# A change to a kernel

A Trainium2 kernel in Tile for eight cores. Each change is traced through the code before it is run; then its result is given, and at the end why.

## The inputs

From the reference program:

~~~python
kernel_name = 'mk_recurrent_d1_jaxref_r8_7f5f96'
_drawn_inputs = setup_float32
def setup_float32(seed: int=0):
    np.random.seed(seed)
    _w = jnp.asarray
    def _L0_attn_setup():
        import jax, jax.numpy as jnp
        import numpy as np
        B, L, DM, H, N = (4, 512, 256, 32, 128)
        HD = DM // H
        key = jax.random.key(0)
        ks = jax.random.split(key, 6)
        x = jax.random.normal(ks[0], (B, L, DM), dtype=jnp.float32)
        Wx = jax.random.normal(ks[1], (DM, 2 * N + H), dtype=jnp.float32) * 0.02
        Wg = jax.random.normal(ks[2], (DM, DM), dtype=jnp.float32) * 0.02
        bg = jnp.zeros((DM,), dtype=jnp.float32)
        Wo = jax.random.normal(ks[3], (DM, DM), dtype=jnp.float32) * 0.02
        A = -1.0 + 0.1 * jax.random.normal(ks[4], (H, N), dtype=jnp.float32)
        Dp = jnp.ones((H,), dtype=jnp.float32)
        return {'x': x, 'Wx': Wx, 'Wg': Wg, 'bg': bg, 'Wo': Wo, 'A': A, 'Dp': Dp}
    _L0_attn_in = _L0_attn_setup()
    def _L0_ffn_setup():
        import jax, jax.numpy as jnp
        import numpy as np
        B, S, D_IN, D_OUT = (4, 256, 256, 256)
        EPS = 1e-10
        key = jax.random.key(0)
        kx, kw, kb = jax.random.split(key, 3)
        x = jax.random.normal(kx, (B, S, D_IN), dtype=jnp.float32)
        weight = jax.random.normal(kw, (D_OUT, D_IN), dtype=jnp.float32) * 0.02
        bias = jax.random.normal(kb, (D_OUT,), dtype=jnp.float32) * 0.02
        return {'x': x, 'weight': weight, 'bias': bias}
    _L0_ffn_in = _L0_ffn_setup()
    _d = {'L0_attn_x': _L0_attn_in['x'], 'L0_attn_Wx': _L0_attn_in['Wx'], 'L0_attn_Wg': _L0_attn_in['Wg'], 'L0_attn_bg': _L0_attn_in['bg'], 'L0_attn_Wo': _L0_attn_in['Wo'], 'L0_attn_A': _L0_attn_in['A'], 'L0_attn_Dp': _L0_attn_in['Dp'], 'L0_ffn_weight': _L0_ffn_in['weight'], 'L0_ffn_bias': _L0_ffn_in['bias']}
    _x0 = _d['L0_attn_x']
    _d['L0_attn_x'] = jax.random.normal(jax.random.fold_in(jax.random.key(0), 1), (2, 2048, 256), dtype=_x0.dtype)
    del _x0
    return _d
def setup_float32(seed=0):
    import zlib
    import numpy as np
    out = dict(_drawn_inputs(seed))
    spreads = {'L0_attn_bg': (0.0, 2.0), 'L0_attn_Dp': (1.0, 0.6)}
    factors = {'L0_attn_Wg': 4.275, 'L0_attn_A': 200.0, 'L0_ffn_bias': 7.047}
    for name, (base, spread) in spreads.items():
        noise = np.random.default_rng([zlib.crc32(name.encode()), seed]).standard_normal(out[name].shape)
        drawn = base * np.exp(spread * noise) if base else spread * noise
        out[name] = jnp.asarray(drawn.astype(out[name].dtype))
    for name, factor in factors.items():
        out[name] = (out[name] * factor).astype(out[name].dtype)
    return out
def setup_inputs():
    return {k: jnp.asarray(v).astype(jnp.bfloat16) for k, v in setup_float32(0).items()}
~~~

## The kernel

This version passes the check below. Lines that stand in the diff are not repeated here, as marked.

~~~python
# ... lines 1 to 231 stand in the diff
~~~

## The check

Each version is built for the chip and then run in the instruction-level simulator with its race detector on. The run must end, and the outputs must be finite and agree with the reference within bounds. A version can fail by a data race, a semaphore race, a deadlock, NaN or inf, wrong values, a read of memory that it has not written, or a refusal by the build. The simulator fills memory that was never written with NaN and refuses most reads of bytes that still belong to an earlier tile. Tile gives a tile its slot at its first write; tiles of one tag take their slots in the order in which the code first writes them, while other ready work may be reordered; a deadlock over slots is found when the kernel is built.

## Change 1, to the kernel above

~~~diff
--- before.py
+++ after.py
@@ -1,231 +1,429 @@
+import functools
 import concourse.bass as bass
 import concourse.tile as tile
 from concourse import mybir
 from concourse.masks import make_identity
-from concourse.kernels.custom_comms.mesh import tile_mesh_allgather_device, tile_mesh_alltoall_device
+from concourse.libnrt import PhysicalAddress, get_dma_mask_from_physical, logical_to_physical_core_id
+from concourse.kernels.custom_comms.operand import DstId, remote_transfer
 BF = mybir.dt.bfloat16
 F32 = mybir.dt.float32
 ALU = mybir.AluOpType
 ACT = mybir.ActivationFunctionType
 AX = mybir.AxisListType
+ENG = mybir.EngineType
 GROUPS = [list(range(8))]
+PHASES = [(0, 6), (6, 12), (12, 16)]
 def input_shard_spec():
     return {
         "L0_attn_x": ("core_a", None, None),
         "L0_attn_A": (("core_b", "hbm"), None),
     }
+@functools.cache
+def chip_plan(parity):
+    phys = [logical_to_physical_core_id(lg, parity, trn_type="TRN2") for lg in range(128)]
+    progs = {}
+    for lg, ps in enumerate(phys):
+        base = lg - lg % 8
+        progs[ps] = (lg % 8, tuple(phys[base:base + 8]))
+    return progs
+def engines(ps, pd, taken, n):
+    free = get_dma_mask_from_physical(ps, pd) & ~taken
+    mine = [e for e in range(16) if free >> e & 1][:n]
+    assert len(mine) == n
+    return sum(1 << e for e in mine)
 def kernel(tc, ins, outs):
     nc = tc.nc
     x, Wx, Wg, bg = ins["L0_attn_x"], ins["L0_attn_Wx"], ins["L0_attn_Wg"], ins["L0_attn_bg"]
     Wo, A, Dp = ins["L0_attn_Wo"], ins["L0_attn_A"], ins["L0_attn_Dp"]
     Wf, bf = ins["L0_ffn_weight"], ins["L0_ffn_bias"]
     out = outs[0]
-    T = 512
-    NC = 2048 // T
-    pid = nc.sync.partition_id()
-    q = pid % 4
-    b4 = nc.tensor.partition_id() // 4 * 4
+    q = nc.sync.partition_id() % 4
+    NT0 = PHASES[0][1]
+    def arms():
+        for arm in tc.SwitchCoreId([ENG.Pool], n=256):
+            ps = arm.pa.phys
+            rank, peers = chip_plan(arm.node_id_4 & 1)[ps]
+            yield ps, rank, peers
+    def xfer(pd, mask, sem, src, dst):
+        pa = PhysicalAddress.from_phys(pd)
+        return remote_transfer(dst_ids=[DstId(rid=pa.rid, pnc=pa.pnc)], dma_engine_mask=mask,
+                               remote_sem=sem.sem, src=src, dst=dst)
+    def group_send(cc, sem, src_of, dst_of):
+        for ps, rank, peers in arms():
+            taken, ts = 0, []
+            base = rank - rank % 4
+            for j in range(4):
+                m = engines(ps, peers[base + j], taken, 4)
+                taken |= m
+                ts.append(xfer(peers[base + j], m, sem, src_of(j), dst_of(rank % 4)))
+            cc.remote_dma_fused(ts)
+    def root_send(cc, sem, src, dst_of, acquire):
+        for ps, rank, peers in arms():
+            cc.remote_dma_fused([xfer(peers[0], engines(ps, peers[0], 0, 8), sem, src, dst_of(rank))])
+            if rank == 0:
+                cc.wait_inc(sem, 64, acquire=[acquire])
     with (
         tc.sbuf_pool(name="const", bufs=1) as cp,
         tc.sbuf_pool(name="work", bufs=2) as wp,
+        tc.sbuf_pool(name="ln", bufs=4) as lp,
         tc.sbuf_pool(name="a", bufs=3) as ap_,
         tc.psum_pool(name="pz", bufs=2) as pz,
         tc.psum_pool(name="py", bufs=1) as py,
         tc.psum_pool(name="pm", bufs=3) as pm,
     ):
-        xs = x[0, :, :]
-        xa = cp.tile([128, 16, 256], BF, name="xa")
-        xv = xs.rearrange("(t p) d -> p t d", p=128)
-        for c in range(4):
-            nc.sync.dma_start(out=xa[:, 4 * c:4 * c + 4, :], in_=xv[:, 4 * c:4 * c + 4, :])
-        wx = cp.tile([128, 2, 288], BF, name="wx")
-        nc.scalar.dma_start(out=wx[:], in_=Wx[:, :].rearrange("(k p) n -> p k n", p=128))
-        wdb = cp.tile([128, 2, 8], BF, name="wdb")
-        nc.sync.dma_start(out=wdb[:], in_=Wx[:, bass.ds(q * 8 + 256, 8)].rearrange("(k p) n -> p k n", p=128))
-        acol_bf = cp.tile([8, 128], BF, name="acol_bf")
-        nc.scalar.dma_start(out=acol_bf[:], in_=A[:, :])
-        xo = cp.tile([128, 4, 256], BF, name="xo")
-        for c in range(4):
-            nc.sync.dma_start(out=xo[:, c, :], in_=xs[bass.ds(q * 128 + c * 512, 128), :])
-        wg = cp.tile([128, 2, 256], BF, name="wg")
-        nc.scalar.dma_start(out=wg[:], in_=Wg[:, :].rearrange("(k p) n -> p k n", p=128))
-        wo = cp.tile([128, 2, 256], BF, name="wo")
-        nc.scalar.dma_start(out=wo[:], in_=Wo[:, :].rearrange("(k p) n -> p k n", p=128))
-        wf = cp.tile([128, 2, 256], BF, name="wf")
-        nc.scalar.dma_start(out=wf[:], in_=Wf[:, :].rearrange("(k p) n -> p k n", p=128))
-        bgc = cp.tile([128, 2], BF, name="bgc")
-        nc.gpsimd.dma_start(out=bgc[:], in_=bg[:].rearrange("(k p) -> p k", p=128))
-        bfr = cp.tile([1, 256], BF, name="bfr")
-        nc.scalar.dma_start(out=bfr[:], in_=bf[:].rearrange("(o n) -> o n", o=1))
-        dph = cp.tile([8, 4], BF, name="dph")
-        nc.gpsimd.dma_start(out=dph[:], in_=Dp[:].rearrange("(s j) -> j s", s=4))
-        ident = cp.tile([128, 128], BF, name="ident")
-        make_identity(nc, ident[:])
-        oh = cp.tile([128, 8, 8], BF, name="oh")
-        nc.vector.memset(oh[:], 0.0)
-        for h in range(8):
-            nc.vector.memset(oh[:, h, h:h + 1], 1.0)
-        ex = cp.tile([8, 4, 256], BF, name="ex")
-        nc.gpsimd.memset(ex[:], 1.0)
-        nc.gpsimd.affine_select(out=ex[:], in_=ex[:], compare_op=ALU.is_ge, fill=0.0, base=0,
-                                pattern=[[-64, 4], [1, 256]], channel_multiplier=-8)
-        nc.gpsimd.affine_select(out=ex[:], in_=ex[:], compare_op=ALU.is_ge, fill=0.0, base=7,
-                                pattern=[[64, 4], [-1, 256]], channel_multiplier=8)
-        ones_r = cp.tile([1, 128], BF, name="ones_r")
-        nc.vector.memset(ones_r[:], 1.0)
-        ones_f = cp.tile([128, 128], F32, name="ones_f")
-        nc.vector.memset(ones_f[:], 1.0)
-        acol = cp.tile([128, 8], F32, name="acol")
-        pt = pm.tile([128, 8], BF, name="m")
-        nc.tensor.transpose(pt[:], acol_bf[:], ident[:8, :8])
-        nc.vector.tensor_copy(acol[:], pt[:])
-        wh = cp.tile([128, 2, 8, 128], BF, name="wh")
-        for k in range(2):
-            nc.vector.tensor_tensor(
-                out=wh[:, k], in0=wx[:, k, 0:128].unsqueeze(1).to_broadcast([128, 8, 128]),
-                in1=wdb[:, k, :].unsqueeze(2).to_broadcast([128, 8, 128]), op=ALU.add)
-        xnT = cp.tile([128, 2, 2048], BF, name="xnT")
-        xoT = cp.tile([128, 2, 512], BF, name="xoT")
-        eps = cp.tile([128, 1], F32, name="eps")
-        nc.vector.memset(eps[:], 1e-5)
-        def norm(src, nt, dstT):
-            st = wp.tile([128, 4, 6], F32, name="st")
-            mv = wp.tile([128, 4, 2], F32, name="mv")
-            for t in range(nt):
-                nc.vector.bn_stats(out=st[:, t, :], in_=src[:, t, :])
-                nc.vector.bn_aggr(out=mv[:, t, :], in_=st[:, t, :])
-            rs = wp.tile([128, 4], F32, name="rs")
-            nc.scalar.activation(rs[:, :nt], mv[:, :nt, 1], ACT.Sqrt, bias=eps[:], scale=1.0)
-            nc.vector.reciprocal(rs[:, :nt], rs[:, :nt])
-            for t in range(nt):
-                xh = wp.tile([128, 256], BF, name="xh")
-                nc.vector.tensor_scalar(out=xh[:], in0=src[:, t, :], scalar1=mv[:, t, 0:1], scalar2=rs[:, t:t + 1],
-                                        op0=ALU.subtract, op1=ALU.mult)
+        xg = cp.tile([128, 4, 3, 2, 128], BF, name="xg")
+        yin0 = cp.tile([32, 3, 128], BF, name="yin0")
+        yin1 = cp.tile([32, 1, 128], BF, name="yin1")
+        ev0 = cp.tile([128, 8, 3, 256], BF, name="ev0")
+        ev1 = cp.tile([128, 8, 1, 256], BF, name="ev1")
+        with (
+            tc.collective(replica_groups=GROUPS, sems=5,
+                          shared_outs=[xg[:], yin0[:], yin1[:], ev0[:], ev1[:]]) as cc,
+            tc.manual_schedule(engines={ENG.PE, ENG.Activation, ENG.DVE, ENG.Pool, ENG.SP}),
+        ):
+            xs = x[0, :, :]
+            xa = cp.tile([128, NT0, 256], BF, name="xa")
+            xv = xs.rearrange("(t p) d -> p t d", p=128)
+            wx = cp.tile([128, 2, 288], BF, name="wx")
+            wdb = cp.tile([128, 2, 8], BF, name="wdb")
+            acol_bf = cp.tile([8, 128], BF, name="acol_bf")
+            xo = cp.tile([128, 4, 256], BF, name="xo")
+            wg = cp.tile([128, 2, 256], BF, name="wg")
+            wo = cp.tile([128, 2, 256], BF, name="wo")
+            wf = cp.tile([128, 2, 256], BF, name="wf")
+            bgc = cp.tile([128, 2], BF, name="bgc")
+            bfr = cp.tile([1, 256], BF, name="bfr")
+            dpr = cp.tile([32, 1], BF, name="dpr")
+            nc.scalar.dma_start(out=xa[:, 0:2, :], in_=xv[:, 0:2, :])
+            nc.scalar.dma_start(out=wx[:], in_=Wx[:, :].rearrange("(k p) n -> p k n", p=128))
+            nc.sync.dma_start(out=wdb[:], in_=Wx[:, bass.ds(q * 8 + 256, 8)].rearrange("(k p) n -> p k n", p=128))
+            nc.scalar.dma_start(out=xa[:, 2:NT0, :], in_=xv[:, 2:NT0, :])
+            nc.scalar.dma_start(out=acol_bf[:], in_=A[:, :])
+            nc.sync.dma_start(out=xo[:], in_=xs.rearrange("(c s p) d -> s p c d", s=4, p=128)[bass.ds(q, 1)]
+                              .rearrange("o p c d -> (o p) c d"))
+            nc.sync.dma_start(out=wg[:], in_=Wg[:, :].rearrange("(k p) n -> p k n", p=128))
+            nc.sync.dma_start(out=wo[:], in_=Wo[:, :].rearrange("(k p) n -> p k n", p=128))
+            nc.sync.dma_start(out=wf[:], in_=Wf[:, :].rearrange("(k p) n -> p k n", p=128))
+            nc.sync.dma_start(out=bgc[:], in_=bg[:].rearrange("(k p) -> p k", p=128))
+            nc.sync.dma_start(out=bfr[:], in_=bf[:].rearrange("(o n) -> o n", o=1))
+            nc.sync.dma_start(out=dpr[:], in_=Dp[:].rearrange("(s o) -> s o", o=1))
+            ident = cp.tile([128, 128], BF, name="ident")
+            make_identity(nc, ident[:])
+            junk = cp.tile([128, 512], BF, name="junk")
+            nc.vector.memset(junk[:], 0.0)
+            ones_r = cp.tile([1, 128], BF, name="ones_r")
+            nc.vector.memset(ones_r[:], 1.0)
+            ones_f = cp.tile([128, 128], F32, name="ones_f")
+            nc.vector.memset(ones_f[:], 1.0)
+            mhalf = cp.tile([128, 2], F32, name="mhalf")
+            nc.vector.memset(mhalf[:], -0.5)
+            for _ in range(8):
+                pj = pm.tile([128, 512], F32, name="m")
+                nc.tensor.matmul(pj[:], lhsT=junk[:, 0:128], rhs=junk[:], start=True, stop=True)
+            se = cp.tile([128, 8], BF, name="se")
+            msk = cp.tile([128, 16], BF, name="msk")
+            with nc.allow_low_precision("sums of one 1 and zeros"):
+                nc.vector.tensor_reduce(out=se[:], in_=ident[:].rearrange("p (t h) -> p h t", h=8), axis=AX.X, op=ALU.add)
+                nc.vector.tensor_reduce(out=msk[:], in_=ident[:].rearrange("p (t h) -> p t h", h=8), axis=AX.X, op=ALU.add)
+            def ln_stats(srcs):
+                n = len(srcs)
+                st = lp.tile([128, 2, 6], F32, name="st")
+                mv = lp.tile([128, 2, 2], F32, name="mv")
+                rs = lp.tile([128, 2], F32, name="rs")
+                for i, s in enumerate(srcs):
+                    nc.vector.bn_stats(out=st[:, i, :], in_=s)
+                for i in range(n):
+                    nc.vector.bn_aggr(out=mv[:, i, :], in_=st[:, i, :])
+                nc.vector.tensor_scalar(out=rs[:, :n], in0=mv[:, :n, 1], scalar1=1e-5, scalar2=None, op0=ALU.add)
+                nc.gpsimd.tensor_tensor(out=rs[:, :n], in0=rs[:, :n], in1=mhalf[:, :n], op=ALU.pow)
+                return srcs, mv, rs
+            def ln_norm(stats):
+                pts = []
+                for i, s in enumerate(stats[0]):
+                    _, mv, rs = stats
+                    xh = lp.tile([128, 256], BF, name="xh")
+                    nc.vector.tensor_scalar(out=xh[:], in0=s, scalar1=mv[:, i, 0:1], scalar2=rs[:, i:i + 1],
+                                            op0=ALU.subtract, op1=ALU.mult)
+                    pt = pm.tile([128, 2, 128], BF, name="m")
+                    for k in range(2):
+                        nc.tensor.transpose(pt[:, k, :], xh[:, 128 * k:128 * k + 128], ident[:])
+                    pts.append(pt)
+                return pts
+            def ln_evac(pts, dsts):
+                for pt, dst in zip(pts, dsts):
+                    nc.vector.tensor_copy(dst, pt[:])
+            x0T = cp.tile([128, NT0, 2, 128], BF, name="x0T")
+            xoT = cp.tile([128, 4, 2, 128], BF, name="xoT")
+            def xt(t, n, k):
+                if t + n <= NT0:
+                    return x0T[:, t:t + n, k, :]
+                c, s = t // 4, t % 4
+                assert s + n <= 4 and t >= NT0
+                return xg[:, s:s + n, c - 1, k, :]
+            wh = cp.tile([128, 2, 8, 128], BF, name="wh")
+            def wh_add(eng, k, h0, h1):
+                eng.tensor_tensor(out=wh[:, k, h0:h1], in0=wx[:, k, 0:128].unsqueeze(1).to_broadcast([128, h1 - h0, 128]),
+                                  in1=wdb[:, k, h0:h1].unsqueeze(2).to_broadcast([128, h1 - h0, 128]), op=ALU.add)
+            dT = [None] * 3
+            d2T = [None] * 3
+            hsT = [None] * 3
+            for p, (lo, hi) in enumerate(PHASES):
+                n = (hi - lo) * 128
+                dT[p] = cp.tile([128, 8, n], BF, name=f"d{p}")
+                d2T[p] = cp.tile([128, 8, n], BF, name=f"dd{p}")
+                hsT[p] = cp.tile([128, n, 8], BF, name=f"hs{p}")
+            def z0(t):
+                z = pz.tile([128, 8, 128], F32, name="z")
+                for h in range(8):
+                    for k in range(2):
+                        nc.tensor.matmul(z[:, h, :], lhsT=wh[:, k, h, :], rhs=x0T[:, t, k, :], start=(k == 0), stop=(k == 1))
+                nc.scalar.activation(dT[0][:, :, 128 * t:128 * t + 128], z[:], ACT.Softplus)
+            def pair(t):
+                return ln_stats([xa[:, t, :], xa[:, t + 1, :]])
+            def sq0(t):
+                dd = dT[0][:, :, 128 * t:128 * t + 128]
+                nc.gpsimd.tensor_tensor(out=d2T[0][:, :, 128 * t:128 * t + 128], in0=dd, in1=dd, op=ALU.mult)
+            s0 = pair(0)
+            s2 = pair(2)
+            pts = ln_norm(s0)
+            wh_add(nc.gpsimd, 1, 0, 4)
+            wh_add(nc.vector, 0, 0, 8)
+            ln_evac(pts, [x0T[:, 0], x0T[:, 1]])
+            wh_add(nc.vector, 1, 4, 8)
+            z0(0)
+            z0(1)
+            pts = ln_norm(s2)
+            s4 = pair(4)
+            ln_evac(pts, [x0T[:, 2], x0T[:, 3]])
+            pts = ln_norm(s4)
+            z0(2)
+            z0(3)
+            ln_evac(pts, [x0T[:, 4], x0T[:, 5]])
+            sq0(0)
+            so12 = ln_stats([xo[:, 1, :], xo[:, 2, :]])
+            so30 = ln_stats([xo[:, 3, :], xo[:, 0, :]])
+            sq0(1)
+            z0(4)
+            z0(5)
+            acol = cp.tile([128, 8], F32, name="acol")
+            pt = pm.tile([128, 8], BF, name="m")
+            nc.tensor.transpose(pt[:], acol_bf[:], ident[:8, :8])
+            nc.vector.tensor_copy(acol[:], pt[:])
+            cT = cp.tile([128, 2048], BF, name="cT")
+            def c_proj(t, n):
+                pc = pm.tile([128, 512], F32, name="m")
+                for k in range(2):
+                    nc.tensor.matmul(pc[:, :128 * n], lhsT=wx[:, k, 128:256], rhs=xt(t, n, k), start=(k == 0), stop=(k == 1))
+                nc.scalar.activation(cT[:, 128 * t:128 * t + 128 * n], pc[:, :128 * n], ACT.Copy)
+            def expo(p, h):
+                n = (PHASES[p][1] - PHASES[p][0]) * 128
+                a = ap_.tile([128, 768], F32, name="a")
+                nc.scalar.activation(a[:, :n], dT[p][:, h, :], ACT.Exp, scale=acol[:, h:h + 1])
+                return a
+            def scan(p, h, a):
+                n = (PHASES[p][1] - PHASES[p][0]) * 128
+                init = 0.0 if p == 0 else hsT[p - 1][:, hsT[p - 1].shape[1] - 1, h:h + 1]
+                nc.vector.tensor_tensor_scan(out=hsT[p][:, :, h], data0=a[:, :n], data1=d2T[p][:, h, :], initial=init,
+                                             op0=ALU.mult, op1=ALU.add)
+            def sq(eng, p, h, lo, hi):
+                dd = dT[p][:, h, lo:hi]
+                eng.tensor_tensor(out=d2T[p][:, h, lo:hi], in0=dd, in1=dd, op=ALU.mult)
+            yT = cp.tile([8, 4, 4, 128], BF, name="yT")
+            def y_groups(p, t, n):
+                lo = PHASES[p][0]
+                pyc = py.tile([128, 512], F32, name="yc")
+                for g in range(8 * n):
+                    o = (t - lo) * 128 + 16 * g
+                    nc.tensor.matmul(pyc[:, 16 * g:16 * g + 16], lhsT=hsT[p][:, o:o + 16, :].rearrange("p t h -> p (t h)"),
+                                     rhs=cT[:, 128 * t + 16 * g:128 * t + 16 * g + 16], start=True, stop=True)
+                return pyc
+            def y_sum(pyc, t, n):
+                ym = wp.tile([128, 512], BF, name="ym")
+                nc.vector.tensor_tensor(out=ym[:, :128 * n].rearrange("p (g t) -> p g t", t=16),
+                                        in0=pyc[:, :128 * n].rearrange("p (g t) -> p g t", t=16),
+                                        in1=msk[:].unsqueeze(1).to_broadcast([128, 8 * n, 16]), op=ALU.mult)
+                ys = pm.tile([8, 512], F32, name="m")
+                nc.tensor.matmul(ys[:, :128 * n], lhsT=se[:], rhs=ym[:, :128 * n], start=True, stop=True)
+                s = t % 4
+                nc.scalar.activation(yT[:, s:s + n, t // 4, :], ys[:, :128 * n].rearrange("p (s l) -> p s l", l=128), ACT.Copy)
+            avs = [expo(0, 0), expo(0, 1)]
+            pts = ln_norm(so12)
+            ln_evac(pts, [xoT[:, 1], xoT[:, 2]])
+            sq(nc.vector, 0, 0, 256, 768)
+            pts = ln_norm(so30)
+            scan(0, 0, avs[0])
+            ln_evac(pts, [xoT[:, 3], xoT[:, 0]])
+            sq(nc.vector, 0, 1, 256, 768)
+            for h in range(3, 8):
+                sq(nc.gpsimd, 0, h, 256, 768)
+                if h == 4:
+                    group_send(cc, cc.sems[0], lambda j: xoT[:, 1:4].rearrange("p c k l -> p (c k l)"),
+                               lambda r: xg[:, r].rearrange("p c k l -> p (c k l)"))
+            cc.wait_inc(cc.sems[0], 16, acquire=[xg[:]])
+            scan(0, 1, avs[1])
+            sq(nc.vector, 0, 2, 256, 768)
+            for h in range(2, 8):
+                scan(0, h, expo(0, h))
+            c_proj(0, 4)
+            c_proj(4, 2)
+            def soft(p):
+                lo, hi = PHASES[p]
+                for hh in range(2):
+                    for t in range(lo, hi, 2):
+                        z = pz.tile([128, 4, 256], F32, name="z")
+                        for i in range(4):
+                            for k in range(2):
+                                nc.tensor.matmul(z[:, i, :], lhsT=wh[:, k, 4 * hh + i, :], rhs=xt(t, 2, k),
+                                                 start=(k == 0), stop=(k == 1))
+                        o = (t - lo) * 128
+                        nc.scalar.activation(dT[p][:, 4 * hh:4 * hh + 4, o:o + 256], z[:], ACT.Softplus)
+            soft(1)
+            n1 = (PHASES[1][1] - PHASES[1][0]) * 128
+            for h in range(8):
+                sq(nc.gpsimd, 1, h, 0, n1)
+            pyc = y_groups(0, 0, 4)
+            for h in range(8):
+                scan(1, h, expo(1, h))
+                if h == 0:
+                    y_sum(pyc, 0, 4)
+                    pyc = y_groups(0, 4, 2)
+                if h == 2:
+                    y_sum(pyc, 4, 2)
+            c_proj(6, 2)
+            c_proj(8, 4)
+            red = cp.tile([128, 1], F32, name="red")
+            sc = cp.tile([128, 4], F32, name="sc")
+            shalf = cp.tile([128, 1], F32, name="shalf")
+            rsc = cp.tile([128, 1], F32, name="rsc")
+            wtn = cp.tile([128, 2, 256], BF, name="wtn")
+            wtm = cp.tile([128, 2, 256], BF, name="wtm")
+            wtT = cp.tile([128, 2, 256], BF, name="wtT")
+            bq = cp.tile([1, 256], F32, name="bq")
+            bhi = cp.tile([1, 256], BF, name="bhi")
+            blo = cp.tile([1, 256], BF, name="blo")
+            bgh = cp.tile([128, 2], F32, name="bgh")
+            ex = cp.tile([32, 256], BF, name="ex")
+            dg = cp.tile([128, 2, 128], BF, name="dg")
+            dpc = cp.tile([128, 2], F32, name="dpc")
+            gT = cp.tile([128, 4, 2, 128], BF, name="gT")
+            g = cp.tile([128, 4, 256], BF, name="g")
+            ob = cp.tile([128, 4, 256], BF, name="ob")
+            soft(2)
+            n2 = (PHASES[2][1] - PHASES[2][0]) * 128
+            for h in range(3):
+                sq(nc.gpsimd, 2, h, 0, n2)
+            nc.gpsimd.memset(ex[:], 1.0)
+            nc.gpsimd.affine_select(out=ex[:], in_=ex[:], compare_op=ALU.is_ge, fill=0.0, base=0,
+                                    pattern=[[1, 256]], channel_multiplier=-8)
+            nc.gpsimd.affine_select(out=ex[:], in_=ex[:], compare_op=ALU.is_ge, fill=0.0, base=7,
+                                    pattern=[[-1, 256]], channel_multiplier=8)
+            for h in range(3, 8):
+                sq(nc.gpsimd, 2, h, 0, n2)
+            nc.vector.tensor_reduce(out=red[:], in_=wf[:].rearrange("p k n -> p (k n)"), axis=AX.X, op=ALU.add,
+                                    apply_absolute_value=True)
+            psc = pm.tile([128, 1], F32, name="m")
+            nc.tensor.matmul(psc[:], lhsT=ones_f[:], rhs=red[:], start=True, stop=True)
+            scan(2, 0, expo(2, 0))
+            nc.vector.tensor_scalar(out=sc[:, 0:1], in0=psc[:], scalar1=1.0 / 65536, scalar2=None, op0=ALU.mult)
+            nc.vector.tensor_scalar(out=sc[:, 1:2], in0=sc[:, 0:1], scalar1=1e-10, scalar2=0.5, op0=ALU.add, op1=ALU.mult)
+            nc.vector.tensor_scalar(out=sc[:, 2:3], in0=sc[:, 1:2], scalar1=-1.0, scalar2=None, op0=ALU.mult)
+            nc.vector.tensor_scalar(out=sc[:, 3:4], in0=sc[:, 0:1], scalar1=0.25, scalar2=None, op0=ALU.mult)
+            nc.vector.tensor_scalar(out=shalf[:], in0=sc[:, 0:1], scalar1=0.5, scalar2=None, op0=ALU.mult)
+            nc.vector.reciprocal(rsc[:], sc[:, 0:1])
+            nc.vector.tensor_scalar(out=wtn[:], in0=wf[:], scalar1=sc[:, 1:2], scalar2=None, op0=ALU.is_gt)
+            nc.vector.tensor_scalar(out=wtm[:], in0=wf[:], scalar1=sc[:, 2:3], scalar2=None, op0=ALU.is_lt)
+            nc.vector.tensor_tensor(out=wtn[:], in0=wtn[:], in1=wtm[:], op=ALU.subtract)
+            nc.vector.tensor_scalar(out=bq[:], in0=bfr[:], scalar1=rsc[0:1, :], scalar2=None, op0=ALU.mult)
+            nc.vector.tensor_copy(bhi[:], bq[:])
+            nc.vector.tensor_tensor(out=blo[:], in0=bq[:], in1=bhi[:], op=ALU.subtract)
+            nc.vector.tensor_scalar(out=bgh[:], in0=bgc[:], scalar1=0.5, scalar2=None, op0=ALU.mult)
+            pyc = y_groups(1, 6, 2)
+            y_sum(pyc, 6, 2)
+            pyc = y_groups(1, 8, 4)
+            scan(2, 1, expo(2, 1))
+            y_sum(pyc, 8, 4)
+            group_send(cc, cc.sems[1], lambda j: yT[:, j, 0:3, :].rearrange("p c l -> p (c l)"),
+                       lambda r: yin0[8 * r:8 * r + 8].rearrange("p c l -> p (c l)"))
+            cc.wait_inc(cc.sems[1], 16, acquire=[yin0[:]])
+            pwt = []
+            for ki in range(2):
                 ptt = pm.tile([128, 2, 128], BF, name="m")
+                for ko in range(2):
+                    nc.tensor.transpose(ptt[:, ko, :], wtn[:, ko, 128 * ki:128 * ki + 128], ident[:])
+                pwt.append(ptt)
+            pd = pm.tile([128, 2], F32, name="m")
+            for k in range(2):
+                nc.tensor.matmul(pd[:, k:k + 1], lhsT=ex[:, 128 * k:128 * k + 128], rhs=dpr[:], start=True, stop=True)
+            scan(2, 2, expo(2, 2))
+            for ki in range(2):
+                nc.vector.tensor_copy(wtT[:, ki, :], pwt[ki][:].rearrange("p k n -> p (k n)"))
+            nc.vector.tensor_copy(dpc[:], pd[:])
+            for k in range(2):
+                nc.vector.tensor_scalar(out=dg[:, k, :], in0=ident[:], scalar1=dpc[:, k:k + 1], scalar2=None, op0=ALU.mult)
+            avs = [expo(2, h) for h in range(3, 6)]
+            scan(2, 3, avs[0])
+            avs += [expo(2, 6)]
+            scan(2, 4, avs[1])
+            avs += [expo(2, 7)]
+            c_proj(12, 4)
+            for m in range(2):
+                pg = pm.tile([128, 512], F32, name="m")
                 for k in range(2):
-                    nc.tensor.transpose(ptt[:, k, :], xh[:, 128 * k:128 * k + 128], ident[:])
-                nc.vector.tensor_copy(dstT[:, :, 128 * t:128 * t + 128], ptt[:])
-        for c in range(4):
-            norm(xa[:, 4 * c:4 * c + 4, :], 4, xnT[:, :, 512 * c:512 * c + 512])
-        norm(xo[:], 4, xoT[:])
-        cT = cp.tile([128, 2048], BF, name="cT")
-        for c in range(4):
-            pc = pm.tile([128, 512], F32, name="m")
-            for k in range(2):
-                nc.tensor.matmul(pc[:], lhsT=wx[:, k, 128:256], rhs=xnT[:, k, 512 * c:512 * c + 512],
-                                 start=(k == 0), stop=(k == 1))
-            nc.vector.tensor_copy(cT[:, 512 * c:512 * c + 512], pc[:])
-        red = cp.tile([128, 1], F32, name="red")
-        nc.vector.tensor_reduce(out=red[:], in_=wf[:].rearrange("p k n -> p (k n)"), axis=AX.X, op=ALU.add,
-                                apply_absolute_value=True)
-        psc = pm.tile([128, 1], F32, name="m")
-        nc.tensor.matmul(psc[:], lhsT=ones_f[:], rhs=red[:], start=True, stop=True)
-        sc = cp.tile([128, 4], F32, name="sc")
-        nc.vector.tensor_scalar(out=sc[:, 0:1], in0=psc[:], scalar1=1.0 / 65536, scalar2=None, op0=ALU.mult)
-        nc.vector.tensor_scalar(out=sc[:, 1:2], in0=sc[:, 0:1], scalar1=1e-10, scalar2=0.5, op0=ALU.add, op1=ALU.mult)
-        nc.vector.tensor_scalar(out=sc[:, 2:3], in0=sc[:, 1:2], scalar1=-1.0, scalar2=None, op0=ALU.mult)
-        nc.vector.tensor_scalar(out=sc[:, 3:4], in0=sc[:, 0:1], scalar1=0.25, scalar2=None, op0=ALU.mult)
-        shalf = cp.tile([128, 1], F32, name="shalf")
-        nc.vector.tensor_scalar(out=shalf[:], in0=sc[:, 0:1], scalar1=0.5, scalar2=None, op0=ALU.mult)
-        rsc = cp.tile([128, 1], F32, name="rsc")
-        nc.vector.reciprocal(rsc[:], sc[:, 0:1])
-        wtn = cp.tile([128, 2, 256], BF, name="wtn")
-        wtm = cp.tile([128, 2, 256], BF, name="wtm")
-        nc.vector.tensor_scalar(out=wtn[:], in0=wf[:], scalar1=sc[:, 1:2], scalar2=None, op0=ALU.is_gt)
-        nc.vector.tensor_scalar(out=wtm[:], in0=wf[:], scalar1=sc[:, 2:3], scalar2=None, op0=ALU.is_lt)
-        nc.vector.tensor_tensor(out=wtn[:], in0=wtn[:], in1=wtm[:], op=ALU.subtract)
-        wtT = cp.tile([128, 2, 256], BF, name="wtT")
-        for ki in range(2):
-            ptt = pm.tile([128, 2, 128], BF, name="m")
-            for ko in range(2):
-                nc.tensor.transpose(ptt[:, ko, :], wtn[:, ko, 128 * ki:128 * ki + 128], ident[:])
-            nc.vector.tensor_copy(wtT[:, ki, :], ptt[:].rearrange("p k n -> p (k n)"))
-        bq = cp.tile([1, 256], F32, name="bq")
-        nc.vector.tensor_scalar(out=bq[:], in0=bfr[:], scalar1=rsc[0:1, :], scalar2=None, op0=ALU.mult)
-        bhi = cp.tile([1, 256], BF, name="bhi")
-        nc.vector.tensor_copy(bhi[:], bq[:])
-        blo = cp.tile([1, 256], BF, name="blo")
-        nc.vector.tensor_tensor(out=blo[:], in0=bq[:], in1=bhi[:], op=ALU.subtract)
-        bgh = cp.tile([128, 2], F32, name="bgh")
-        nc.vector.tensor_scalar(out=bgh[:], in0=bgc[:], scalar1=0.5, scalar2=None, op0=ALU.mult)
-        dg = cp.tile([128, 2, 128], BF, name="dg")
-        pd = pm.tile([128, 2], F32, name="m")
-        for k in range(2):
-            for s in range(4):
-                nc.tensor.matmul(pd[:, k:k + 1], lhsT=ex[:, s, 128 * k:128 * k + 128], rhs=dph[:, s:s + 1],
-                                 start=(s == 0), stop=(s == 3))
-        dpc = cp.tile([128, 2], F32, name="dpc")
-        nc.vector.tensor_copy(dpc[:], pd[:])
-        for k in range(2):
-            nc.vector.tensor_scalar(out=dg[:, k, :], in0=ident[:], scalar1=dpc[:, k:k + 1], scalar2=None, op0=ALU.mult)
-        gT = cp.tile([128, 2, 512], BF, name="gT")
-        for m in range(2):
-            pg = pm.tile([128, 512], F32, name="m")
-            for k in range(2):
-                nc.tensor.matmul(pg[:], lhsT=wg[:, k, 128 * m:128 * m + 128], rhs=xoT[:, k, :], start=(k == 0), stop=(k == 1))
-            nc.scalar.activation(gT[:, m, :], pg[:], ACT.Tanh, bias=bgh[:, m:m + 1], scale=0.5)
-        g = cp.tile([128, 4, 256], BF, name="g")
-        for c in range(4):
-            pf = pm.tile([128, 256], F32, name="m")
-            for k in range(2):
-                nc.tensor.matmul(pf[:], lhsT=xoT[:, k, 128 * c:128 * c + 128], rhs=wtT[:, k, :], start=(k == 0), stop=False)
-            nc.tensor.matmul(pf[:], lhsT=ones_r[:], rhs=bhi[:], start=False, stop=False)
-            nc.tensor.matmul(pf[:], lhsT=ones_r[:], rhs=blo[:], start=False, stop=True)
-            th = wp.tile([128, 256], F32, name="th")
-            nc.scalar.activation(th[:], pf[:], ACT.Tanh, scale=shalf[:])
-            nc.vector.scalar_tensor_tensor(out=g[:, c, :], in0=th[:], scalar=1.0, in1=pf[:], op0=ALU.add, op1=ALU.mult)
-        carry = cp.tile([128, 8], F32, name="carry")
-        nc.vector.memset(carry[:], 0.0)
-        yout = cp.tile([8, 8, 512], BF, name="yout")
-        for c in range(NC):
-            d = wp.tile([128, 8, T], BF, name="d")
-            d2 = wp.tile([128, 8, T], BF, name="d2")
-            for h2 in range(4):
-                z = pz.tile([128, 2, T], F32, name="z")
-                for i in range(2):
-                    for k in range(2):
-                        nc.tensor.matmul(z[:, i, :], lhsT=wh[:, k, 2 * h2 + i, :], rhs=xnT[:, k, T * c:T * c + T],
-                                         start=(k == 0), stop=(k == 1))
-                nc.scalar.activation(d[:, 2 * h2:2 * h2 + 2, :], z[:], ACT.Softplus)
-                nc.gpsimd.tensor_tensor(out=d2[:, 2 * h2:2 * h2 + 2, :], in0=d[:, 2 * h2:2 * h2 + 2, :],
-                                        in1=d[:, 2 * h2:2 * h2 + 2, :], op=ALU.mult)
-            yp = py.tile([8, T], F32, name="yp")
-            for h in range(8):
-                a = ap_.tile([128, T], F32, name="a")
-                nc.scalar.activation(a[:], d[:, h, :], ACT.Exp, scale=acol[:, h:h + 1])
-                hs = ap_.tile([128, T], BF, name="hs")
-                nc.vector.tensor_tensor_scan(out=hs[:], data0=a[:], data1=d2[:, h, :], initial=carry[:, h:h + 1],
-                                             op0=ALU.mult, op1=ALU.add)
-                nc.gpsimd.tensor_copy(carry[:, h:h + 1], hs[:, T - 1:T])
-                pr = ap_.tile([128, T], BF, name="pr")
-                nc.vector.tensor_tensor(out=pr[:], in0=hs[:], in1=cT[:, T * c:T * c + T], op=ALU.mult)
-                nc.tensor.matmul(yp[:], lhsT=oh[:, h, :], rhs=pr[:], start=(h == 0), stop=(h == 7))
-            for half in range(2):
-                nc.vector.tensor_copy(yout[:, 4 * half:4 * half + 4, 128 * c:128 * c + 128],
-                                      yp[:].rearrange("p (s f) -> p s f", s=4))
-        yin = cp.tile([8, 8, 512], BF, name="yin")
-        tile_mesh_alltoall_device(tc, yin[:], yout[:], replica_groups=GROUPS)
-        ob = cp.tile([128, 1024], BF, name="ob")
-        for c in range(4):
-            pyh = pm.tile([128, 2, 128], F32, name="m")
-            for m in range(2):
-                nc.tensor.matmul(pyh[:, m, :], lhsT=dg[:, m, :], rhs=xoT[:, m, 128 * c:128 * c + 128], start=True, stop=False)
-                for s in range(4):
-                    nc.tensor.matmul(pyh[:, m, :], lhsT=ex[:, s, 128 * m:128 * m + 128],
-                                     rhs=yin[:, bass.ds(b4 + s, 1), 128 * c:128 * c + 128].rearrange("p o f -> p (o f)"),
-                                     start=False, stop=(s == 3))
-            yf = wp.tile([128, 2, 128], BF, name="yf")
-            nc.vector.scalar_tensor_tensor(out=yf[:], in0=gT[:, :, 128 * c:128 * c + 128], scalar=1.0, in1=pyh[:],
-                                           op0=ALU.add, op1=ALU.mult)
-            ps = pm.tile([128, 256], F32, name="m")
-            for k in range(2):
-                nc.tensor.matmul(ps[:], lhsT=yf[:, k, :], rhs=wo[:, k, :], start=(k == 0), stop=(k == 1))
-            t1 = wp.tile([128, 256], F32, name="t1")
-            nc.vector.scalar_tensor_tensor(out=t1[:], in0=ps[:], scalar=sc[:, 3:4], in1=g[:, c, :], op0=ALU.mult, op1=ALU.mult)
-            nc.vector.tensor_tensor(out=ob[:, 256 * c:256 * c + 256], in0=t1[:], in1=xo[:, c, :], op=ALU.add)
-        every = cp.tile([128, 8, 1024], BF, name="every")
-        tile_mesh_allgather_device(tc, every[:], ob[:], "R p f -> S p R f", replica_groups=GROUPS)
-        for r in range(8):
-            ov = out[r // 4].rearrange("(c s p) d -> s p c d", s=4, p=128)
-            eng = nc.sync if r % 2 else nc.scalar
-            eng.dma_start(out=ov[r % 4], in_=every[:, r, :].rearrange("p (c d) -> p c d", c=4))
+                    nc.tensor.matmul(pg[:], lhsT=wg[:, k, 128 * m:128 * m + 128], rhs=xoT[:, :, k, :], start=(k == 0), stop=(k == 1))
+                nc.scalar.activation(gT[:, :, m, :], pg[:].rearrange("p (c l) -> p c l", l=128), ACT.Tanh,
+                                     bias=bgh[:, m:m + 1], scale=0.5)
+            pend = []
+            for c in range(4):
+                pf = pm.tile([128, 256], F32, name="m")
+                for k in range(2):
+                    nc.tensor.matmul(pf[:], lhsT=xoT[:, c, k, :], rhs=wtT[:, k, :], start=(k == 0), stop=False)
+                nc.tensor.matmul(pf[:], lhsT=ones_r[:], rhs=bhi[:], start=False, stop=False)
+                nc.tensor.matmul(pf[:], lhsT=ones_r[:], rhs=blo[:], start=False, stop=True)
+                th = lp.tile([128, 256], F32, name="th")
+                nc.scalar.activation(th[:], pf[:], ACT.Tanh, scale=shalf[:])
+                pend.append((th, pf))
+                if c == 1:
+                    scan(2, 5, avs[2])
+                if c >= 1:
+                    th, pf_ = pend[c - 1]
+                    nc.vector.scalar_tensor_tensor(out=g[:, c - 1, :], in0=th[:], scalar=1.0, in1=pf_[:], op0=ALU.add, op1=ALU.mult)
+            scan(2, 6, avs[3])
+            th, pf_ = pend[3]
+            nc.vector.scalar_tensor_tensor(out=g[:, 3, :], in0=th[:], scalar=1.0, in1=pf_[:], op0=ALU.add, op1=ALU.mult)
+            def final_gate(c, yin, i):
+                pyh = pm.tile([128, 2, 128], F32, name="m")
+                for m in range(2):
+                    nc.tensor.matmul(pyh[:, m, :], lhsT=dg[:, m, :], rhs=xoT[:, c, m, :], start=True, stop=False)
+                    nc.tensor.matmul(pyh[:, m, :], lhsT=ex[:, 128 * m:128 * m + 128], rhs=yin[:, i, :], start=False, stop=True)
+                yf = lp.tile([128, 2, 128], BF, name="yf")
+                nc.vector.scalar_tensor_tensor(out=yf[:], in0=gT[:, c], scalar=1.0, in1=pyh[:], op0=ALU.add, op1=ALU.mult)
+                ps = pm.tile([128, 256], F32, name="m")
+                for k in range(2):
+                    nc.tensor.matmul(ps[:], lhsT=yf[:, k, :], rhs=wo[:, k, :], start=(k == 0), stop=(k == 1))
+                return ps
+            def final_add(c, ps, eng):
+                t1 = lp.tile([128, 256], F32, name="t1")
+                nc.vector.scalar_tensor_tensor(out=t1[:], in0=ps[:], scalar=sc[:, 3:4], in1=g[:, c, :], op0=ALU.mult, op1=ALU.mult)
+                eng.tensor_tensor(out=ob[:, c, :], in0=t1[:], in1=xo[:, c, :], op=ALU.add)
+            pss = [final_gate(c, yin0, c) for c in range(2)]
+            scan(2, 7, avs[4])
+            for c in range(2):
+                final_add(c, pss[c], nc.gpsimd)
+            ps = final_gate(2, yin0, 2)
+            final_add(2, ps, nc.gpsimd)
+            pyc = y_groups(2, 12, 4)
+            y_sum(pyc, 12, 4)
+            group_send(cc, cc.sems[2], lambda j: yT[:, j, 3, :], lambda r: yin1[8 * r:8 * r + 8, 0, :])
+            cc.wait_inc(cc.sems[2], 16, acquire=[yin1[:]])
+            root_send(cc, cc.sems[3], ob[:, 0:3].rearrange("p c d -> p (c d)"),
+                      lambda r: ev0[:, r].rearrange("p c d -> p (c d)"), ev0[:])
+            ps = final_gate(3, yin1, 0)
+            final_add(3, ps, nc.vector)
+            root_send(cc, cc.sems[4], ob[:, 3], lambda r: ev1[:, r, 0], ev1[:])
+            for b in range(2):
+                for c in range(3):
+                    ov = out[b, 512 * c:512 * c + 512, :].rearrange("(s p) d -> p s d", p=128)
+                    nc.sync.dma_start(out=ov, in_=ev0[:, 4 * b:4 * b + 4, c, :])
+            for b in range(2):
+                ov = out[b, 1536:2048, :].rearrange("(s p) d -> p s d", p=128)
+                (nc.sync if b else nc.scalar).dma_start(out=ov, in_=ev1[:, 4 * b:4 * b + 4, 0, :])
~~~

### Trace

1. Hunks in diff order.
 - Imports and helpers: mesh allgather and alltoall go; `chip_plan`, `engines`, `PHASES`, `xfer`, `group_send` and `root_send` come in.
 - Pools: `lp` (bufs 4) is added; `pz` 2, `py` 1, `pm` 3 remain in PSUM.
 - Remote buffers: `xg`, `yin0`, `yin1`, `ev0`, `ev1`, with five semaphores under `tc.collective`, and `manual_schedule` on five engines.
 - Loads: `xa` holds 6 tiles, `xo` comes in one DMA, `dpr` is `[32,1]`.
 - Layernorm: Pool `pow` replaces Sqrt; the remaining tiles come from peers.
 - Scan: three phases, with h stored as `hsT[p][:, n, 8]`.
 - y: 16-wide matmul groups, `msk`, `se`, `yT`.
 - Tail: gates, `ob` in two parts, gather to rank 0, output DMAs.

2. PSUM space. `z` is 8*128*4 = 4096 B, two banks, so two slots take four banks. `yc` is one bank and `m` three. That makes 8 of 8. The later `z` `[128,4,256]` F32 is also 4096 B. It fits.

3. SBUF space. The d, dd and hs tiles take 3*(12288+12288+8192) = 98304 B. `ev0` is 12288, `xg` 6144, `a` 9216; the other tiles are about 40 KB. This is well under the 208 KiB usable.

4. Do the PSUM groups disturb each other? In `z0`, four heads share a bank. Head h runs k=0 (start) then k=1 before head h+1 starts. The next start clears bits, not data, and the earlier group is finished. `y_groups` uses single matmuls with start and stop both set; `pyh` finishes m=0 before m=1. `pf` has one group per tile. No open group is cleared.

5. Does `pm` deadlock? Stage by stage on three slots: `ln_norm` holds two and `ln_evac` follows before the next `ln_norm`. `pwt` holds two and `pd` the third; all three are read by DVE after `scan(2,2)`, before the next `m` tile must be released. In the gate loop, `pf` 0, 1, 2 are live at most: `pf0` is consumed at c=1, `pf1` at c=2, so `pf3` finds a slot. In the tail: pyh0, ps0, pyh1, then ps1 takes pyh0's slot after `yf`. pyh2 finds pyh1's slot free, since ps1 already needed the `yf` that read pyh1. No cycle.

6. Does tag `a` (3 slots) deadlock? `avs` takes heads 3, 4, 5. `expo(2,6)` follows `scan(2,3)`, and `expo(2,7)` follows `scan(2,4)`. Each release precedes the claim. `yc` with one slot: each `y_sum` precedes the next `y_groups`. It closes. In `lp`, five `ln_stats` calls use 4 slots; the fifth (`so30`) reuses `s0`'s, whose readers came earlier.

7. Is every byte of `d2T` written before a scan? Phase 0: `sq0(0)` and `sq0(1)` cover columns 0–255 of all heads; 256–768 is DVE for heads 0, 1, 2 and Pool for 3–7. Phase 1: Pool for 0–7 over 768 columns. Phase 2: heads 0–2, then 3–7, over 512. Complete.

8. Tile indices. A rank sends `xoT[:, 1:4]`, tiles 4c+q for c=1..3, into `xg[:, q]`. `xt(6,2)` gives s=2, c=1: `xg[:, 2:4, 0]`, tiles 6 and 7. `xt(12,4)` gives `xg[:, 0:4, 2]`, tiles 12–15. Tiles 4 and 5 come from `x0T`. Right. `c_proj` covers 0–3, 4–5, 6–7, 8–11, 12–15, each before its `y_groups`.

9. The y arithmetic. `lhsT` has 128 columns ordered (t, h), and out row 8t+h, column t' is kept where t equals t'. `msk[p,t]` is 1 where p//8 = t, and `se[p,h]` is 1 where p%8 = h. So `ys[h, t]` is the wanted sum over N. `ym` reads one PSUM input, which is legal. Transposes write even unit-step runs. `yT[:, s:s+n, t//4]` fills c=0 (0,4), c=1 (4,2) and (6,2), c=2 (8,4), c=3 (12,4). `yin0[8r:8r+8]` puts head 8r+j at that row, and `ex` row p covers columns 8p to 8p+7, as does `dpr`. Right.

10. Is the scan's `initial` legal? It is now a bf16 `[128,1]` column of `hsT[p-1]`. The Trainium skill's page on DVE scalar operands lets a pointer scalar be read at its own dtype and converted. The old `carry` held the same bf16-rounded value. All inputs start at partition 0, so the quadrant hazard is absent. Pool `pow` with F32 SBUF operands touches no PSUM; the Trainium skill does not say whether Pool takes that op.

11. Semaphore counts. `group_send` issues four transfers on 4 engines each. A receiver gets four senders times 4, which equals `wait_inc(...,16)` at one per engine. `root_send` is 8 ranks times 8 engines = 64. Each semaphore has one wait and one stage, so no other stage's increments can meet it. The four masks use 4*4 = 16 distinct engines; the route mask is not printed, so the `assert` cannot be checked.

12. Cross-core cycles. Each rank sends on `sems[0]` before waiting on it; the same holds for 1 and 2. Rank 0 waits on `sems[3]` only after its own send, and the others reach their `sems[3]` send after `sems[2]`, for which rank 0 has already sent. `final_add(3)` is on DVE and does not need Pool past the wait. No cycle.

13. Are sources overwritten in flight? `yT[:, j, 0:3]` is in flight when `y_sum(pyc, 12, 4)` writes `yT[:, :, 3]`: disjoint bytes. `ob[:, 0:3]` against `ob[:, 3]`: disjoint. `xoT` is never rewritten. Destinations are single-use `cp` tiles listed in `shared_outs`, so an early remote write hits no earlier tile.

14. Who writes `ev0` before the output DMAs? On rank 0, all eight ranks do, and `cc.wait_inc(sem, 64, acquire=[acquire])` covers it. On ranks 1–7, nobody writes `ev0` or `ev1`, since `peers[0]` is the only destination. Yet `nc.sync.dma_start(out=ov, in_=ev0[...])` is unconditional. Those ranks copy unwritten SBUF into their own `out`. Is that a failure? It is if every core's output is compared or such a DMA read is refused. It is not if the full output is taken from rank 0. The kernel before wrote the complete output on every core, which leaves this open, and the lines that pick the compared core are not printed. The explicit `rank == 0` branch, with a gather only to `peers[0]`, fits a check of one core. On rank 0 the output index is right: rank 4b+s, chunk c goes to rows 512c+128s.

15. Weighing. The riskiest new access is the output DMA from `ev0`/`ev1`. On rank 0 it is closed by the 64-count wait; on the other ranks it stays unwritten and would give NaN or an unwritten read if examined. The engine masks and `pow` on Pool are smaller risks. Slots, banks, counts and indices all close. The forecast is a pass, with the non-root outputs as the main doubt.

Verdict before the run: it passes the check (chance of passing: 69 in 100).

### Result

The version read memory that it had not written, or went out of bounds.

~~~text
concourse.bass_interp.WorkerFailure: Worker process crashed during simulation: 5 (exit code 1), 6 (exit code 1), 7 (exit code 1), 8 (exit code 1)
Worker 5 raised RuntimeError: Attempt to read data for sbuf tensor ev0_120 (id: 9) accessed memory that's uninitialized
(The other workers' errors are in this exception's `raised`, and on stderr.)
~~~

## Trying a fix

Step 14 found it: worker 5's error names `ev0_120`, the `ev0` that `root_send` fills only on `peers[0]`, while every core copies it to `out`. Sending to all eight peers, with 8 senders times 4 engines = 32 awaited everywhere, supplies both `ev0` and `ev1`.

~~~diff
--- before.py
+++ after.py
@@ -60,7 +60,7 @@
     def root_send(cc, sem, src, dst_of, acquire):
         for ps, rank, peers in arms():
-            cc.remote_dma_fused([xfer(peers[0], engines(ps, peers[0], 0, 8), sem, src, dst_of(rank))])
-            if rank == 0:
-                cc.wait_inc(sem, 64, acquire=[acquire])
+            for pd in peers:
+                cc.remote_dma_fused([xfer(pd, engines(ps, pd, 0, 4), sem, src, dst_of(rank))])
+        cc.wait_inc(sem, 32, acquire=[acquire])
     with (
         tc.sbuf_pool(name="const", bufs=1) as cp,
~~~

All eight slots of `ev0` and `ev1` are now written on every core, and the output DMAs wait for 32 increments. No tile is added. Each send asks for four engines to one peer, so the `assert` is likely to hold, though the route masks are not printed. The first read may have stopped the run before a later count or race fault could show. A pass is more likely than not. Chance of passing: 70 in 100.

The patched version passed the check.

The run confirms that all-peer sends with a count of 32 satisfy the check; the patched version was not run on a chip. The patch cures the fault: every core's `ev0` and `ev1` now have writers and a wait. It gives up the gather to rank 0 alone. If only rank 0's output counts, which no printed line shows, output DMAs confined to rank 0 would be another repair.

## Why change 1 failed

The check's own list decides: a DMA read of SBUF bytes that the version has not written fails, whichever core makes it. Before the change, `tile_mesh_allgather_device` filled `every` on all eight cores, so unconditional output DMAs always had written bytes to read. On a chip, the DMAs of the failing version would copy old SBUF bytes into the non-root `out`.

The trace in hindsight. Step 14 reached the exact place and drew the wrong conclusion. It made failure depend on whether "every core's output is compared or such a DMA read is refused". The second condition was already settled: the check lists the unwritten read as a failure, with no exception for a core whose output is not compared. Step 15 carried the error into its pass.

Step 12 treats `cc.wait_inc` as something rank 0 stops at. It only declares a count, and later accesses of the acquired buffers wait. Its finding of no cycle stands. Step 3 puts the tiles outside its list at about 40 KB; with all their slots counted they come to about 62 KB, so the total is about 188 KB per partition. That still fits in 208 KiB, but it is not well under it. The slot counts, the 98304-byte sum and the failing version's 16 and 64 increments hold on recount.

To carry over. When an allgather becomes a gather to one rank, check that every unconditional later read of the gathered buffer has a writer on the other ranks too. In this check, a DMA that reads unwritten bytes fails even when nobody compares the output that it fills.
